# A change to a kernel

A Trainium2 kernel in raw Bass. Each change is traced through the code before it is run; then its result is given, and at the end why.

## The inputs

From the reference program:

~~~python
kernel_name = 'mk_xattn_ffn_d1_seqx_r8_d9cb2f'
~~~

The reference program's inputs, by name, type and shape:

~~~text
x: float32 [16, 128, 256]
ctx_2048: float32 [16, 128, 256]
mask_BxS2_ff1: float32 [16, 128]
L0_xattn_Wq: float32 [256, 256]
L0_xattn_bq: float32 [256]
L0_xattn_Wk: float32 [256, 256]
L0_xattn_bk: float32 [256]
L0_xattn_Wv: float32 [256, 256]
L0_xattn_bv: float32 [256]
L0_xattn_Wqf: float32 [64, 16]
L0_xattn_Wkf: float32 [64, 16]
L0_xattn_Wo: float32 [256, 256]
L0_xattn_bo: float32 [256]
L0_ffn_gate_w: float32 [256, 8]
L0_ffn_w1: float32 [8, 256, 896]
L0_ffn_w2: float32 [8, 896, 256]
L0_ffn_w3: float32 [8, 256, 896]
~~~

## The kernel

This version passes the check below. Parts that the changes do not touch are left out, as marked.

~~~python
from contextlib import ExitStack
import concourse.bass as bass
from concourse import mybir
P = 128
T, D = 2048, 256
NT = T // P
KD = D // P
NH, HD, FD = 16, 16, 64
HALF = NH * FD // KD
PAIRS = NH // 2
AUG = HD + 1
E, M = 8, 896
MB = M // P
MC = M // 2
# ... lines 15 to 20 stand in the diff
W13, W2 = KD * M, MB * D
WALL = 2 * W13 + W2
PIECE = 2 * WALL // (NT - 4)
# ... lines 24 to 28 left out
U32 = mybir.dt.uint32
ALU = mybir.AluOpType
ACT = mybir.ActivationFunctionType
AX = mybir.AxisListType
def build(nc, x, ctx, maskT, wqT, bq, wkT, bk, wvT, bv, bdq, bdk, woT, bo, gate, w1, w2, w3, out):
    bucket = nc.dram_tensor("bucket", [PAD_AT + P, ROW], F32, kind="Internal").ap()
    with ExitStack() as stack:
        def sb(name, shape, dt=F32):
            return stack.enter_context(nc.sbuf_tensor(name, shape, dt))
        def sem(name):
            return stack.enter_context(nc.semaphore(name))
        bank = [stack.enter_context(nc.psum_tensor(f"bank{i}", [P, 512], F32)) for i in range(8)]
# ... lines 41 to 44 left out
        ones = sb("ones", [P, P], BF16)
        before = sb("before", [P, P], BF16)
        expert_no = sb("expert_no", [P, E])
        expert_base = sb("expert_base", [P, E])
        token_id = sb("token_id", [P, NT], U32)
        minus_half = sb("minus_half", [P, NT])
# ... lines 51 to 56 stand in the diff
        mask_s = sb("mask_s", [P, NT])
        x_all = sb("x_all", [P, NT * D])
        c_in = sb("c_in", [P, D])
        stats = sb("stats", [P, NT, 6])
        mv = sb("mv", [P, NT, 2])
# ... lines 62 to 75 stand in the diff
        mv2 = sb("mv2", [P, 2])
        rs2 = sb("rs2", [P, 5])
        xn2 = sb("xn2", [P, D])
        rows = sb("rows", [P, 2, ROW])
        x2T = sb("x2T", [P, KD, P])
        neg_max = sb("neg_max", [P, 1])
        ex = sb("ex", [P, E])
        ex_sum = sb("ex_sum", [P, 1])
        inv_sum = sb("inv_sum", [P, 1])
        prob = sb("prob", [P, E])
        best = sb("best", [P, 8])
        best_i = sb("best_i", [P, 8], U32)
        best_f = sb("best_f", [P, 2])
        top_sum = sb("top_sum", [P, 1])
        inv_top = sb("inv_top", [P, 1])
        pick = sb("pick", [P, 2, E])
        chosen = sb("chosen", [P, E], BF16)
        counted = sb("counted", [P, E], BF16)
        slot_of = sb("slot_of", [P, E])
        picked = sb("picked", [P, 2, E])
        slot_f = sb("slot_f", [P, 2])
        slot = sb("slot", [P, 2], U32)
# ... lines 98 to 109 left out
        tab_count = sb("tab_count", [1, E], I32)
        active = sb("active", [1, ROUNDS])
        used = sb("used", [1, 2])
# ... lines 113 to 131 stand in the diff
        kv_done, kv_ready, qkv_done = sem("kv_done"), sem("kv_ready"), sem("qkv_done")
        den_step, att_ready = sem("den_step"), sem("att_ready")
        attT_done, attT_ready, proj_done = sem("attT_done"), sem("attT_ready"), sem("proj_done")
        xb_ready, x2_ready, x2_stored = sem("xb_ready"), sem("x2_ready"), sem("x2_stored")
        stats2_ready, mv2_ready, rs2_step = sem("stats2_ready"), sem("mv2_ready"), sem("rs2_step")
        xn2_ready, rows_ready = sem("xn2_ready"), sem("rows_ready")
        x2T_done, x2T_ready, logits_done = sem("x2T_done"), sem("x2T_ready"), sem("logits_done")
        max_ready, exp_ready, top_step, chosen_ready = sem("max_ready"), sem("exp_ready"), sem("top_step"), sem("chosen_ready")
        rank_done, slot_step, slot_ready, scattered = sem("rank_done"), sem("slot_step"), sem("slot_ready"), sem("scattered")
        counts_done, list_step, list_ready, pads_stored = sem("counts_done"), sem("list_step"), sem("list_ready"), sem("pads_stored")
        pad0_stored = sem("pad0_stored")
        gate_pass = sem("gate_pass")
        x_in_loaded = [sem(f"x_in_loaded{i}") for i in range(4)]
        xT_done, x_hi_ready, x_lo_ready = sem("xT_done"), sem("x_hi_ready"), sem("x_lo_ready")
        h_done, silu_ready, g_ready = sem("h_done"), sem("silu_ready"), sem("g_ready")
        gT_done, g_hi_ready, g_lo_ready = sem("gT_done"), sem("g_hi_ready"), sem("g_lo_ready")
        y_done, y_ready, y_added, meta_ready = sem("y_done"), sem("y_ready"), sem("y_added"), sem("meta_ready")
        def settle(eng):
            eng.sem_inc(gate_pass, 1)
        def steps_of_attention(eng, step, between=None):
            step(0)
            if between:
                between()
            step(1)
            step(2)
            with eng.Fori(3, NT - 3) as s:
                step(s)
            for s in range(NT - 3, NT + 3):
                step(s)
        def live(s, ahead):
            return not isinstance(s, int) or 0 <= s + ahead < NT
        def piece_of(s):
            return s - 2 if not isinstance(s, int) or 2 <= s < NT - 2 else None
# ... lines 165 to 172 left out
        def tile_live(t, ahead):
            return not isinstance(t, int) or t + ahead >= 0
        def tiles_used(eng):
            return eng.value_load(tab_used[0:1, 0:1], min_val=0, max_val=4 * ROUNDS - SURE) + SURE
        def weight_rows(e):
            return (
                (0, W13, w1[e].rearrange("(k p) m -> p k m", p=P), M),
                (W13, W13, w3[e].rearrange("(k p) m -> p k m", p=P), M),
                (2 * W13, W2, w2[e].rearrange("(k p) m -> p k m", p=P), D),
            )
# ... lines 183 to 217 stand in the diff
                    sp.dma_start(c_in[:], ctx[bass.ds((s + 1) * P, P), :]).then_inc(c_loaded, 16)
# ... lines 219 to 224 stand in the diff
                n = sp.value_load(tab_count[0:1, e:e + 1], min_val=0, max_val=T)
                done = pad0_stored if e == 0 else pads_stored
                sp.dma_start(bucket[bass.ds(n + e * CAP, P), :], pad_rows[:]).then_inc(done, 16)
            for e in range(2, E):
                sp.wait_ge(expert_ready, max(2, e - 1))
                load_expert(e)
                sp.wait_ge(raw_loaded[e % 2], 48 * (e // 2 + 1))
                sp.sem_inc(raw_ready, 1)
        @block.gpsimd
        def _(pool):
            pool.memset(pad_rows[:], 0.0).then_inc(zeroed, 1)
            pool.memset(ident[:], 0.0).then_inc(zeroed, 1)
            pool.memset(before[:], 0.0).then_inc(zeroed, 1)
# ... lines 238 to 255 left out
            def inverse_root(r, var, half, step_sem, done):
                pool.tensor_scalar(r[0], var, EPS, None, ALU.add).then_inc(step_sem, 1)
                pool.wait_ge(step_sem, done + 1)
                pool.tensor_tensor(r[1], r[0], half, ALU.pow).then_inc(step_sem, 1)
                pool.wait_ge(step_sem, done + 2)
                pool.tensor_tensor(r[2], r[1], r[1], ALU.mult).then_inc(step_sem, 1)
                pool.wait_ge(step_sem, done + 3)
                pool.tensor_tensor(r[3], r[2], r[0], ALU.mult).then_inc(step_sem, 1)
                pool.wait_ge(step_sem, done + 4)
                settle(pool)
                pool.tensor_scalar(r[2], r[3], -0.5, 1.5, ALU.mult, ALU.add).then_inc(step_sem, 1)
                pool.wait_ge(step_sem, done + 5)
                pool.tensor_tensor(r[4], r[1], r[2], ALU.mult).then_inc(step_sem, 1)
            def inverse_roots(a, b, done):
                pool.wait_ge(mv_ready, b)
                settle(pool)
                inverse_root([rs1[:, i, a:b] for i in range(5)], mv[:, a:b, 1], minus_half[:, a:b], rs1_step, done)
# ... lines 273 to 278 stand in the diff
                    pool.wait_ge(slot_ready, s - 2)
                    settle(pool)
# ... lines 281 to 286 stand in the diff
                    last = low_piece(piece * PIECE, PIECE)
                    if isinstance(s, int) and s == NT - 3:
                        last.then_inc(expert_ready, 2)
                if live(s, -1):
                    pool.wait_ge(mv2_ready, s)
                    settle(pool)
                    inverse_root([rs2[:, i:i + 1] for i in range(5)], mv2[:, 1:2], minus_half[:, 0:1], rs2_step, 6 * (s - 1))
# ... lines 294 to 302 stand in the diff
            def add(t, v):
                pool.wait_ge(y_ready, t + 1)
                if tile_live(t, -1):
                    pool.wait_ge(y_added, 16 * t)
                settle(pool)
                pool.indirect_dma_start(out=out, out_offset=bass.IndirectOffsetOnAxis(ap=meta[:, v, 0:1].bitcast(U32), axis=0),
                                        in_=y[:, v, :], in_offset=None, compute_op=ALU.add).then_inc(y_added, 16)
# ... lines 310 to 330 left out
        def _(pe):
            def transposes(s):
                pe.wait_ge(xn_ready, s + 1)
                pe.wait_ge(c_loaded, 16 * (s + 1))
                for i, src in enumerate((xn, c_in)):
                    for k in range(KD):
                        last = nc.tensor.transpose(bank[4][:, (KD * i + k) * P:(KD * i + k + 1) * P],
                                                   src[:, k * P:(k + 1) * P], ident[:])
                last.then_inc(tr_done, 1)
            def project(b, w, at, done):
                for h in range(KD):
                    for k in range(KD):
                        last = nc.tensor.matmul(bank[b][:, h * P:(h + 1) * P], w[:, k, h * P:(h + 1) * P],
                                                xcT[:, at + k, :], start=(k == 0), stop=(k == KD - 1))
                last.then_inc(done, 1)
            def query_features(h):
                for j in range(HALF // P):
# ... lines 348 to 394 stand in the diff
                        pe.wait_ge(exp_ready, s - 1)
                    for k in range(KD):
                        last = nc.tensor.transpose(bank[7][:, k * P:(k + 1) * P],
# ... lines 398 to 431 stand in the diff
            pe.wait_ge(list_ready, 6)
            def x_transposes(t, u):
                pe.wait_ge(x_in_loaded[u], 16 * (t // 4 + 1))
                for k in range(KD):
                    last = nc.tensor.transpose(bank[7][:, k * P:(k + 1) * P], x_in[:, u, k * P:(k + 1) * P], ident[:])
                last.then_inc(xT_done, 1)
            def slot_at(t):
                e = pe.value_load(tab_expert[0:1, bass.ds(t, 1)], min_val=0, max_val=E - 1)
                return e, pe.snap((e % 2) * WALL)
            def hidden(t):
                e, at = slot_at(t)
# ... lines 443 to 467 left out
            def mix(t, u):
# ... lines 469 to 472 left out
                for k in range(MB):
                    if k in (0, MC // P):
                        pe.wait_ge(g_ready, 2 * t + (1 if k == 0 else 2))
                    b, at = (4, k) if k < 4 else (5, k - 4)
                    last = nc.tensor.transpose(bank[b][:, at * P:(at + 1) * P], g[:, k * P:(k + 1) * P], ident[:])
                    if k in (3, MB - 1):
                        last.then_inc(gT_done, 1)
            x_transposes(0, 0)
            rounds_of_mixture(pe, mix)
            output(tiles_used(pe) - 1)
        @block.scalar
# ... lines 484 to 490 stand in the diff
                    last = nc.scalar.activation(dst[:, h, :], bank[b][:, h * P:(h + 1) * P], ACT.Identity,
                                                bias=bias[:, h:h + 1])
# ... lines 493 to 532 stand in the diff
                at = act.value_load(tab_row[0:1, bass.ds(t, 1)], min_val=0, max_val=PAD_AT)
                if tile_live(t, -4):
                    act.wait_ge(meta_ready, t - 3)
                act.dma_start(x_in[:, u, :], bucket[bass.ds(at, P), :]).then_inc(x_in_loaded[u], 16)
            def evacuate_x(t):
                act.wait_ge(xT_done, t + 1)
                nc.scalar.copy(x_hi[:].rearrange("p k n -> p (k n)"), bank[7][:, 0:D]).then_inc(x_hi_ready, 1)
# ... lines 540 to 557 left out
            act.wait_ge(scattered, 32 * NT)
# ... lines 559 to 569 left out
            settle(act)
        @block.vector
# ... lines 572 to 579 stand in the diff
                    nc.vector.bn_aggr(mv[:, n, :], stats[:, n, :]).then_inc(mv_ready, 1)
            def normalise(s):
                nc.vector.tensor_scalar(xn[:], x_all[:, bass.ds(s * D, D)], mv[:, bass.ds(s, 1), 0:1].rearrange("p a b -> p (a b)"),
# ... lines 583 to 671 stand in the diff
                        dve.wait_ge(x2_stored, 16 * s)
                    nc.vector.tensor_tensor(x2[:], bank[3][:, 0:D], xb[:], ALU.add).then_inc(x2_ready, 1)
                    dve.wait_ge(x2_ready, s)
                    nc.vector.bn_stats(stats2[:], x2[:]).then_inc(stats2_ready, 1)
# ... lines 676 to 687 stand in the diff
                ins.then_inc(list_step, 1)
                dve.wait_ge(list_step, done[0])
            def wide(a):
                return a.rearrange("a (o e) -> a o e", o=1).to_broadcast([1, TILES, E])
# ... lines 692 to 694 left out
            link(nc.vector.tensor_tensor(more[:], n_row[:].rearrange("a (e o) -> a e o", o=1).to_broadcast([1, E, NT]),
                                         steps[:], ALU.is_gt))
            link(nc.vector.tensor_reduce(n_tiles[:], more[:], AX.X, ALU.add))
# ... lines 698 to 723 left out
            def split_x(t, u):
# ... lines 725 to 729 left out
                nc.vector.tensor_copy(meta[:, u, :].bitcast(U32), x_in[:, u, D:ROW].bitcast(U32)).then_inc(meta_ready, 1)
            def mix(t, u):
                for c in range(2):
                    dve.wait_ge(silu_ready, 2 * t + (c + 1))
                    nc.vector.tensor_tensor(g[:, c * MC:(c + 1) * MC], bank[2 + c][:, 0:MC], silu[:, c, :],
                                            ALU.mult).then_inc(g_ready, 1)
                split_x(t + 1, (u + 1) % 4)
                for i, (b, n) in enumerate(((4, 4), (5, MB - 4))):
                    dve.wait_ge(g_hi_ready, 2 * t + (i + 1))
                    last = nc.vector.tensor_tensor(g_lo[:, 4 * i:4 * i + n, :].rearrange("p k n -> p (k n)"),
                                                   bank[b][:, 0:n * P],
                                                   g_hi[:, 4 * i:4 * i + n, :].rearrange("p k n -> p (k n)").bitcast(F32),
                                                   ALU.subtract)
                last.then_inc(g_lo_ready, 1)
                if tile_live(t, -1):
                    first = dve.value_load(tab_first[0:1, bass.ds(t, 1)], min_val=0, max_val=1)
                    with dve.If(first):
                        e = dve.value_load(tab_expert[0:1, bass.ds(t, 1)], min_val=1, max_val=E - 2)
                        dve.wait_ge(y_done, t)
                        dve.wait_ge(raw_ready, e + 2)
                        settle(dve)
                        at = dve.snap(((e + 1) % 2) * WALL)
                        for i in range(3):
                            high_piece(at + i * W13, W13)
            split_x(0, 0)
            rounds_of_mixture(dve, mix)
def kernel(**inputs):
# ... lines 757 to 759 left out
    def block_diagonal(w):
        wide = np.zeros((P, HALF), w.dtype)
# ... lines 762 to 781 left out
~~~

## The check

Each version is built for the chip and then run in the instruction-level simulator with its race detector on. The run must end, and the outputs must be finite and agree with the reference within bounds. A version can fail by a data race, a semaphore race, a deadlock, NaN or inf, wrong values, a read of memory that it has not written, or a refusal by the build. The simulator fills memory that was never written with NaN and refuses most reads of bytes that still belong to an earlier tile.

## Change 1, to the kernel above

~~~diff
--- before.py
+++ after.py
@@ -15,6 +15,7 @@
 ROW = D + 2
 CAP = T + P
 PAD_AT = E * CAP
+X_CUT = (0, 3, 7, 11, NT)
 SURE = 2 * T // P
 ROUNDS = SURE // 4 + E // 4
 TILES = 4 * ROUNDS + 2
@@ -51,6 +52,9 @@
         pad_rows = sb("pad_rows", [P, ROW])
         wq_s, wk_s, wv_s, wo_s = (sb(n, [P, KD, D]) for n in ("wq_s", "wk_s", "wv_s", "wo_s"))
         bdq_s, bdk_s = sb("bdq_s", [P, HALF]), sb("bdk_s", [P, HALF])
+        wide_halves = sb("wide_halves", [P, 4, KD, D], F32R)
+        wv_hi, wv_lo, wo_hi, wo_lo = (wide_halves[:, i] for i in range(4))
+        bdk_hi, bdk_lo = sb("bdk_hi", [P, HALF], F32R), sb("bdk_lo", [P, HALF], F32R)
         bq_s, bk_s = sb("bq_s", [P, KD]), sb("bk_s", [P, KD])
         bv_s, bo_s = sb("bv_s", [P, D]), sb("bo_s", [P, D])
         gate_s = sb("gate_s", [P, KD, E])
@@ -62,14 +66,16 @@
         rs1 = sb("rs1", [P, 5, NT])
         xn = sb("xn", [P, D])
         xcT = sb("xcT", [P, 2 * KD, P])
-        qT, kT = sb("qT", [P, KD, P]), sb("kT", [P, KD, P])
+        c_hi, c_lo = sb("c_hi", [P, KD, P], F32R), sb("c_lo", [P, KD, P], F32R)
+        qT = sb("qT", [P, KD, P])
+        kT_hi, kT_lo = sb("kT_hi", [P, KD, P], F32R), sb("kT_lo", [P, KD, P], F32R)
         v_aug = sb("v_aug", [P, NH, AUG])
         qf, kf = sb("qf", [P, NH * FD]), sb("kf", [P, NH * FD])
         kv = sb("kv", [P, PAIRS, 2 * AUG])
         den = sb("den", [P, NH])
         rden = sb("rden", [P, NH])
         att = sb("att", [P, NH, HD])
-        attT = sb("attT", [P, KD, P])
+        attT_hi, attT_lo = sb("attT_hi", [P, KD, P], F32R), sb("attT_lo", [P, KD, P], F32R)
         xb = sb("xb", [P, D])
         x2 = sb("x2", [P, D])
         stats2 = sb("stats2", [P, 6])
@@ -113,19 +119,23 @@
         tab_active = sb("tab_active", [1, ROUNDS], I32)
         tab_used = sb("tab_used", [1, 1], I32)
         meta = sb("meta", [P, 4, 2])
-        x_hi, x_lo = sb("x_hi", [P, KD, P], F32R), sb("x_lo", [P, KD, P], F32R)
-        g_hi, g_lo = sb("g_hi", [P, MB, P], F32R), sb("g_lo", [P, MB, P], F32R)
+        x_hi, x_lo = c_hi, c_lo
+        halves = wide_halves[:].rearrange("p i k d -> p (i k d)")
+        g_hi = halves[:, 0:M].rearrange("p (k n) -> p k n", n=P)
+        g_lo = halves[:, M:2 * M].rearrange("p (k n) -> p k n", n=P)
         y = x_all[:, 0:4 * D].rearrange("p (u d) -> p u d", u=4)
         silu = x_all[:, 4 * D:4 * D + M].rearrange("p (c m) -> p c m", c=2)
         g = x_all[:, 4 * D + M:4 * D + 2 * M]
         x_in = x_all[:, 4 * D + 2 * M:4 * D + 2 * M + 4 * ROW].rearrange("p (u d) -> p u d", u=4)
         x_loaded = [sem(f"x_loaded{i}") for i in range(4)]
-        att_w_loaded, out_w_loaded, c_loaded = sem("att_w_loaded"), sem("out_w_loaded"), sem("c_loaded")
+        kv_w_loaded, att_w_loaded, out_w_loaded, c_loaded = sem("kv_w_loaded"), sem("att_w_loaded"), sem("out_w_loaded"), sem("c_loaded")
+        att_halves, out_halves, c_hi_ready, c_lo_ready = sem("att_halves"), sem("out_halves"), sem("c_hi_ready"), sem("c_lo_ready")
+        kT_lo_ready, attT_lo_ready = sem("kT_lo_ready"), sem("attT_lo_ready")
         raw_loaded = [sem("raw_loaded0"), sem("raw_loaded1")]
         raw_ready, hi_ready, expert_ready = sem("raw_ready"), sem("hi_ready"), sem("expert_ready")
         consts_ready, zeroed = sem("consts_ready"), sem("zeroed")
         stats_ready, mv_ready, rs1_step, xn_ready = sem("stats_ready"), sem("mv_ready"), sem("rs1_step"), sem("xn_ready")
-        tr_done, xcT_ready = sem("tr_done"), sem("xcT_ready")
+        tr_done = sem("tr_done")
         k_done, q_done, v_done = sem("k_done"), sem("q_done"), sem("v_done")
         kT_ready, qT_ready, v_ready = sem("kT_ready"), sem("qT_ready"), sem("v_ready")
         kf_done, qf_done, kf_ready, qf_ready = sem("kf_done"), sem("qf_done"), sem("kf_ready"), sem("qf_ready")
@@ -183,35 +193,21 @@
         block = stack.enter_context(nc.Block())
         @block.sync
         def _(sp):
-            def load_expert(e):
-                for at, n, src, width in weight_rows(e):
+            def load_expert(e, parts=slice(0, 3)):
+                for at, n, src, width in weight_rows(e)[parts]:
                     dst = raw[:, (e % 2) * WALL + at:(e % 2) * WALL + at + n]
                     sp.dma_start(dst.rearrange("p (k m) -> p k m", m=width), src).then_inc(raw_loaded[e % 2], 16)
-            for i in range(4):
-                w = NT // 4 * D
-                src = x[i * (T // 4):(i + 1) * (T // 4), :].rearrange("(n p) d -> p n d", p=P)
-                sp.dma_start(x_all[:, i * w:(i + 1) * w].rearrange("p (n d) -> p n d", d=D), src).then_inc(x_loaded[i], 16)
+            for i, (a, b) in enumerate(zip(X_CUT, X_CUT[1:])):
+                src = x[a * P:b * P, :].rearrange("(n p) d -> p n d", p=P)
+                sp.dma_start(x_all[:, a * D:b * D].rearrange("p (n d) -> p n d", d=D), src).then_inc(x_loaded[i], 16)
                 if i == 0:
                     sp.dma_start(c_in[:], ctx[0:P, :]).then_inc(c_loaded, 16)
-                    for dst, src in ((wk_s, wkT), (wq_s, wqT), (wv_s, wvT)):
-                        sp.dma_start(dst[:], src.rearrange("(k p) n -> p k n", p=P)).then_inc(att_w_loaded, 16)
-                    for dst, src in ((bk_s, bk), (bq_s, bq)):
-                        sp.dma_start(dst[:], src).then_inc(att_w_loaded, 16)
-                    sp.dma_start(bv_s[:], bv.to_broadcast([P, D])).then_inc(att_w_loaded, 16)
-                    sp.dma_start(mask_s[:], maskT).then_inc(att_w_loaded, 16)
-                    for dst, src in ((bdk_s, bdk), (bdq_s, bdq)):
-                        sp.dma_start(dst[:], src).then_inc(att_w_loaded, 16)
             sp.dma_start(wo_s[:], woT.rearrange("(k p) n -> p k n", p=P)).then_inc(out_w_loaded, 16)
             sp.dma_start(gate_s[:], gate.rearrange("(k p) n -> p k n", p=P)).then_inc(out_w_loaded, 16)
             sp.dma_start(bo_s[:], bo.to_broadcast([P, D])).then_inc(out_w_loaded, 16)
-            load_expert(0)
-            load_expert(1)
             sp.wait_ge(consts_ready, 1)
             sp.dma_start(out[T:T + P, :], pad_rows[:, 0:D]).then_inc(x2_stored, 16)
             sp.dma_start(bucket[PAD_AT:PAD_AT + P, :], pad_rows[:]).then_inc(pads_stored, 16)
-            for e in range(2):
-                sp.wait_ge(raw_loaded[e], 48)
-                sp.sem_inc(raw_ready, 1)
             def step(s):
                 if live(s, 1):
                     sp.wait_ge(tr_done, s + 1)
@@ -219,6 +215,14 @@
                 if live(s, -1):
                     sp.wait_ge(x2_ready, s)
                     sp.dma_start(out[bass.ds((s - 1) * P, P), :], x2[:]).then_inc(x2_stored, 16)
+                if isinstance(s, int) and s < 3:
+                    load_expert(0 if s < 2 else 1, slice(0, 2) if s == 0 else slice(2, 3) if s == 1 else slice(1, 3))
+                    if s == 1:
+                        load_expert(1, slice(0, 1))
+                    if s == 2:
+                        for e in range(2):
+                            sp.wait_ge(raw_loaded[e], 48)
+                            sp.sem_inc(raw_ready, 1)
             steps_of_attention(sp, step)
             sp.wait_ge(list_ready, 1)
             for e in range(E):
@@ -273,6 +277,9 @@
             def low_piece(at, n):
                 return pool.tensor_tensor(w_lo[:, bass.ds(at, n)], raw[:, bass.ds(at, n)],
                                           w_hi[:, bass.ds(at, n)].bitcast(F32), ALU.subtract)
+            def low_context(s):
+                pool.wait_ge(c_hi_ready, s + 1)
+                pool.tensor_tensor(c_lo[:], xcT[:, KD:2 * KD, :], c_hi[:].bitcast(F32), ALU.subtract).then_inc(c_lo_ready, 1)
             def step(s):
                 if live(s, -3):
                     pool.wait_ge(rows_ready, s - 2)
@@ -281,6 +288,8 @@
                     for k in range(2):
                         pool.indirect_dma_start(out=bucket, out_offset=bass.IndirectOffsetOnAxis(ap=slot[:, k:k + 1], axis=0),
                                                 in_=rows[:, k, :], in_offset=None).then_inc(scattered, 16)
+                if live(s, 1):
+                    low_context(s + 1)
                 piece = piece_of(s)
                 if piece is not None:
                     pool.wait_ge(hi_ready, s - 1)
@@ -294,9 +303,10 @@
                 if live(s, 0):
                     pool.tensor_tensor(xb[:], x_all[:, bass.ds(s * D, D)], bo_s[:], ALU.add).then_inc(xb_ready, 1)
             pool.wait_ge(consts_ready, 2)
-            inverse_roots(0, 4, 0)
+            inverse_roots(0, X_CUT[1], 0)
+            low_context(0)
             pool.wait_ge(out_w_loaded, 48)
-            steps_of_attention(pool, step, lambda: inverse_roots(4, NT, 6))
+            steps_of_attention(pool, step, lambda: inverse_roots(X_CUT[1], NT, 6))
             pool.wait_ge(x2_stored, 16 * (NT + 1))
             pool.wait_ge(list_ready, 6)
             settle(pool)
@@ -348,47 +358,72 @@
                     last = nc.tensor.matmul(bank[h][:, j * P:(j + 1) * P], bdq_s[:, j * P:(j + 1) * P],
                                             qT[:, h, :], start=True, stop=True)
                 last.then_inc(qf_done, 1)
+            def halves_product(out_ap, lhs, rhs, start, stop):
+                (a_hi, a_lo), (b_hi, b_lo) = lhs, rhs
+                nc.tensor.matmul(out_ap, a_hi, b_hi, start=start, stop=False)
+                nc.tensor.matmul(out_ap, a_hi, b_lo, start=False, stop=False)
+                return nc.tensor.matmul(out_ap, a_lo, b_hi, start=False, stop=stop)
+            def read(s, js):
+                for j in js:
+                    last = nc.tensor.matmul(bank[3][:, j * 2 * AUG:(j + 1) * 2 * AUG], qf[:, j * P:(j + 1) * P],
+                                            kv[:, j, :], start=True, stop=True)
+                return last
+            def gather(s, js):
+                for j in js:
+                    last = nc.tensor.matmul(bank[2][:, j * 2 * AUG:(j + 1) * 2 * AUG], kf[:, j * P:(j + 1) * P],
+                                            v_aug[:, 2 * j:2 * j + 2, :], start=True, stop=True)
+                return last
             def step(s):
                 if live(s, 0):
-                    pe.wait_ge(xcT_ready, s + 1)
+                    pe.wait_ge(c_lo_ready, s + 1)
+                    for k in range(KD):
+                        last = halves_product(bank[6][:, 0:D], (c_hi[:, k, :], c_lo[:, k, :]),
+                                              (wv_hi[:, k, :], wv_lo[:, k, :]), k == 0, k == KD - 1)
+                    last.then_inc(v_done, 1)
                     if live(s, -1):
                         pe.wait_ge(qf_ready, 2 * s - 1)
                     project(0, wk_s, KD, k_done)
+                if live(s, -3):
+                    pe.wait_ge(chosen_ready, s - 2)
+                    if live(s, -4):
+                        pe.wait_ge(slot_ready, s - 3)
+                    nc.tensor.matmul(bank[4][:, 0:E], before[:], chosen[:], start=True, stop=False)
+                    nc.tensor.matmul(bank[4][:, 0:E], ones[:], counted[:], start=False, stop=True).then_inc(rank_done, 1)
+                if live(s, -1):
+                    pe.wait_ge(qf_ready, 2 * s)
+                    pe.wait_ge(kv_ready, 2 * s)
+                    if live(s, -2):
+                        pe.wait_ge(x2_ready, s - 1)
+                    read(s - 1, range(PAIRS // 2))
+                if live(s, 0):
+                    project(1, wq_s, 0, q_done)
                 if live(s, -2):
                     pe.wait_ge(xn2_ready, s - 1)
                     for k in range(KD):
                         last = nc.tensor.transpose(bank[7][:, k * P:(k + 1) * P], xn2[:, k * P:(k + 1) * P], ident[:])
                     last.then_inc(x2T_done, 1)
-                if live(s, -1):
-                    pe.wait_ge(qf_ready, 2 * s)
-                    pe.wait_ge(kv_ready, 2 * s)
-                    if live(s, -2):
-                        pe.wait_ge(x2_ready, s - 1)
-                    for j in range(PAIRS):
-                        last = nc.tensor.matmul(bank[3][:, j * 2 * AUG:(j + 1) * 2 * AUG], qf[:, j * P:(j + 1) * P],
-                                                kv[:, j, :], start=True, stop=True)
-                    last.then_inc(qkv_done, 1)
-                if live(s, 0):
-                    project(1, wq_s, 0, q_done)
-                if live(s, -2):
-                    pe.wait_ge(x2T_ready, s - 1)
-                    for k in range(KD):
-                        last = nc.tensor.matmul(bank[7][:, 0:E], x2T[:, k, :], gate_s[:, k, :],
-                                                start=(k == 0), stop=(k == KD - 1))
-                    last.then_inc(logits_done, 1)
-                if live(s, 0):
-                    for k in range(KD):
-                        last = nc.tensor.matmul(bank[2][:, 0:D], xcT[:, KD + k, :], wv_s[:, k, :],
-                                                start=(k == 0), stop=(k == KD - 1))
-                    last.then_inc(v_done, 1)
                 if live(s, 1):
                     if live(s, -3):
                         pe.wait_ge(slot_ready, s - 2)
                     transposes(s + 1)
-                if live(s, 0):
-                    pe.wait_ge(kT_ready, s + 1)
-                    for h in range(KD):
-                        nc.tensor.matmul(bank[5 + h][:], kT[:, h, :], bdk_s[:], start=True, stop=True).then_inc(kf_done, 1)
+                for h in range(KD):
+                    if live(s, 0):
+                        pe.wait_ge(kT_lo_ready, s + 1)
+                        pe.wait_ge(v_ready, s + 1)
+                        halves_product(bank[5 + h][:], (kT_hi[:, h, :], kT_lo[:, h, :]), (bdk_hi[:], bdk_lo[:]),
+                                       True, True).then_inc(kf_done, 1)
+                    if h == 0 and live(s, -2):
+                        pe.wait_ge(x2T_ready, s - 1)
+                        for k in range(KD):
+                            last = nc.tensor.matmul(bank[7][:, 0:E], x2T[:, k, :], gate_s[:, k, :],
+                                                    start=(k == 0), stop=(k == KD - 1))
+                        last.then_inc(logits_done, 1)
+                if live(s, -1):
+                    read(s - 1, range(PAIRS // 2, PAIRS)).then_inc(qkv_done, 1)
+                if live(s, 0):
+                    pe.wait_ge(qT_ready, s + 1)
+                    query_features(0)
+                    query_features(1)
                 if live(s, -1):
                     pe.wait_ge(att_ready, s)
                     if live(s, -2):
@@ -398,34 +433,27 @@
                                                    att[:].rearrange("p h d -> p (h d)")[:, k * P:(k + 1) * P], ident[:])
                     last.then_inc(attT_done, 1)
                 if live(s, 0):
-                    pe.wait_ge(qT_ready, s + 1)
-                    query_features(0)
-                if live(s, -1):
-                    pe.wait_ge(attT_ready, s)
+                    pe.wait_ge(kf_ready, 2 * s + 1)
+                    if live(s, -1):
+                        pe.wait_ge(kv_ready, 2 * s)
+                    gather(s, range(PAIRS // 2))
+                if live(s, -1):
+                    pe.wait_ge(attT_lo_ready, s)
+                    if isinstance(s, int) and s == 1:
+                        pe.wait_ge(out_halves, 2)
                     for k in range(KD):
-                        last = nc.tensor.matmul(bank[3][:, 0:D], attT[:, k, :], wo_s[:, k, :],
-                                                start=(k == 0), stop=(k == KD - 1))
+                        last = halves_product(bank[3][:, 0:D], (attT_hi[:, k, :], attT_lo[:, k, :]),
+                                              (wo_hi[:, k, :], wo_lo[:, k, :]), k == 0, k == KD - 1)
                     last.then_inc(proj_done, 1)
                 if live(s, 0):
-                    query_features(1)
                     pe.wait_ge(kf_ready, 2 * s + 2)
-                    pe.wait_ge(v_ready, s + 1)
-                    for j in range(PAIRS):
-                        last = nc.tensor.matmul(bank[2][:, j * 2 * AUG:(j + 1) * 2 * AUG], kf[:, j * P:(j + 1) * P],
-                                                v_aug[:, 2 * j:2 * j + 2, :], start=True, stop=True)
-                    last.then_inc(kv_done, 1)
-                if live(s, -2):
-                    pe.wait_ge(chosen_ready, s - 1)
-                    if live(s, -3):
-                        pe.wait_ge(slot_ready, s - 2)
-                    if live(s, 1):
-                        pe.wait_ge(xcT_ready, s + 2)
-                    nc.tensor.matmul(bank[4][:, 0:E], before[:], chosen[:], start=True, stop=False)
-                    nc.tensor.matmul(bank[4][:, 0:E], ones[:], counted[:], start=False, stop=True).then_inc(rank_done, 1)
+                    gather(s, range(PAIRS // 2, PAIRS)).then_inc(kv_done, 1)
             pe.wait_ge(consts_ready, 2)
             transposes(0)
-            pe.wait_ge(att_w_loaded, 144)
+            pe.wait_ge(kv_w_loaded, 64)
+            pe.wait_ge(att_w_loaded, 80)
             pe.wait_ge(out_w_loaded, 48)
+            pe.wait_ge(att_halves, 4)
             steps_of_attention(pe, step)
             pe.wait_ge(slot_ready, NT)
             nc.tensor.matmul(bank[4][:, 0:E], ones[:], counted[:], start=True, stop=True).then_inc(counts_done, 1)
@@ -484,7 +512,8 @@
         def _(act):
             def evacuate_transposes(s):
                 act.wait_ge(tr_done, s + 1)
-                nc.scalar.copy(xcT[:].rearrange("p k n -> p (k n)"), bank[4][:]).then_inc(xcT_ready, 1)
+                nc.scalar.copy(c_hi[:].rearrange("p k n -> p (k n)"), bank[4][:, KD * P:2 * KD * P])
+                nc.scalar.copy(xcT[:].rearrange("p k n -> p (k n)"), bank[4][:]).then_inc(c_hi_ready, 1)
             def add_bias(b, dst, bias, done, ready, s):
                 act.wait_ge(done, s + 1)
                 for h in range(KD):
@@ -493,40 +522,47 @@
                 last.then_inc(ready, 1)
             def step(s):
                 if live(s, 0):
-                    add_bias(0, kT, bk_s, k_done, kT_ready, s)
+                    add_bias(0, kT_hi, bk_s, k_done, kT_ready, s)
+                    add_bias(1, qT, bq_s, q_done, qT_ready, s)
                 if live(s, -2):
                     act.wait_ge(x2T_done, s - 1)
                     nc.scalar.copy(x2T[:].rearrange("p k n -> p (k n)"), bank[7][:, 0:D]).then_inc(x2T_ready, 1)
-                if live(s, 0):
-                    add_bias(1, qT, bq_s, q_done, qT_ready, s)
+                if live(s, 1):
+                    evacuate_transposes(s + 1)
                 if live(s, -2):
                     act.wait_ge(max_ready, s - 1)
                     nc.scalar.activation(ex[:], bank[7][:, 0:E], ACT.Exp, bias=neg_max[:],
                                          accum_out=ex_sum[:]).then_inc(exp_ready, 1)
-                if live(s, 1):
-                    evacuate_transposes(s + 1)
+                if live(s, 0):
+                    for h in range(KD):
+                        act.wait_ge(qf_done, 2 * s + (h + 1))
+                        nc.scalar.activation(qf[:, h * HALF:(h + 1) * HALF], bank[h][:], ACT.Relu).then_inc(qf_ready, 1)
                 if live(s, -1):
                     act.wait_ge(attT_done, s)
-                    nc.scalar.copy(attT[:].rearrange("p k n -> p (k n)"), bank[7][:, 0:D]).then_inc(attT_ready, 1)
-                if live(s, 0):
-                    act.wait_ge(qf_done, 2 * s + 1)
-                    nc.scalar.activation(qf[:, 0:HALF], bank[0][:], ACT.Relu).then_inc(qf_ready, 1)
+                    nc.scalar.copy(attT_hi[:].rearrange("p k n -> p (k n)"), bank[7][:, 0:D]).then_inc(attT_ready, 1)
                 if live(s, -2):
                     if live(s, -3):
                         act.wait_ge(scattered, 32 * (s - 2))
                     nc.scalar.copy(rows[:, :, 0:D],
                                    xn2[:].rearrange("p (o d) -> p o d", o=1).to_broadcast([P, 2, D])).then_inc(rows_ready, 1)
                 if live(s, 0):
-                    act.wait_ge(qf_done, 2 * s + 2)
-                    nc.scalar.activation(qf[:, HALF:2 * HALF], bank[1][:], ACT.Relu).then_inc(qf_ready, 1)
                     act.wait_ge(kv_done, s + 1)
                     for i in range(2):
                         lo = i * FD
                         src = bank[2][lo:lo + FD, 0:PAIRS * 2 * AUG].rearrange("p (j c) -> p j c", c=2 * AUG)
                         nc.scalar.copy(kv[lo:lo + FD, :, i * AUG:(i + 1) * AUG],
                                        src[:, :, i * AUG:(i + 1) * AUG]).then_inc(kv_ready, 1)
+            for dst, src in ((wv_s, wvT), (wk_s, wkT)):
+                act.dma_start(dst[:], src.rearrange("(k p) n -> p k n", p=P)).then_inc(kv_w_loaded, 16)
+            act.dma_start(bk_s[:], bk).then_inc(kv_w_loaded, 16)
+            act.dma_start(bdk_s[:], bdk).then_inc(att_w_loaded, 16)
+            act.dma_start(bv_s[:], bv.to_broadcast([P, D])).then_inc(kv_w_loaded, 16)
+            act.dma_start(wq_s[:], wqT.rearrange("(k p) n -> p k n", p=P)).then_inc(att_w_loaded, 16)
+            for dst, src in ((bq_s, bq), (mask_s, maskT), (bdq_s, bdq)):
+                act.dma_start(dst[:], src).then_inc(att_w_loaded, 16)
             evacuate_transposes(0)
-            act.wait_ge(att_w_loaded, 144)
+            act.wait_ge(kv_w_loaded, 64)
+            act.wait_ge(att_w_loaded, 80)
             act.wait_ge(consts_ready, 2)
             steps_of_attention(act, step)
             def load(t, u):
@@ -572,8 +608,8 @@
         def _(dve):
             def statistics(a, b):
                 for n in range(a, b):
-                    if n % 4 == 0:
-                        dve.wait_ge(x_loaded[n // 4], 16)
+                    if n in X_CUT:
+                        dve.wait_ge(x_loaded[X_CUT.index(n)], 16)
                     nc.vector.bn_stats(stats[:, n, :], x_all[:, n * D:(n + 1) * D]).then_inc(stats_ready, 1)
                 for n in range(a, b):
                     dve.wait_ge(stats_ready, n + 1)
@@ -583,89 +619,114 @@
                                         rs1[:, 4, bass.ds(s, 1)], ALU.subtract, ALU.mult).then_inc(xn_ready, 1)
             def high_piece(at, n):
                 nc.vector.tensor_copy(w_hi[:, bass.ds(at, n)], raw[:, bass.ds(at, n)]).then_inc(hi_ready, 1)
-            statistics(0, 4)
+            def split_weights(done, *weights):
+                for hi, lo, of in weights:
+                    nc.vector.tensor_copy(hi, of).then_inc(done, 1)
+                for i, (hi, lo, of) in enumerate(weights):
+                    dve.wait_ge(done, i + 1)
+                    nc.vector.tensor_tensor(lo, of, hi.bitcast(F32), ALU.subtract).then_inc(done, 1)
+            statistics(0, X_CUT[1])
             dve.wait_ge(rs1_step, 6)
             normalise(0)
             dve.wait_ge(tr_done, 1)
             normalise(1)
-            dve.wait_ge(att_w_loaded, 144)
+            dve.wait_ge(kv_w_loaded, 64)
+            dve.wait_ge(att_w_loaded, 80)
+            split_weights(att_halves, (wv_hi, wv_lo, wv_s[:]), (bdk_hi[:], bdk_lo[:], bdk_s[:]))
             dve.wait_ge(consts_ready, 2)
+            def slots(s):
+                n = 3 * (s - 3)
+                dve.wait_ge(rank_done, s - 2)
+                nc.vector.tensor_tensor(slot_of[:], bank[4][:, 0:E], expert_base[:], ALU.add).then_inc(slot_step, 1)
+                nc.vector.tensor_tensor(counted[:], counted[:], chosen[:], ALU.add)
+                dve.wait_ge(slot_step, n + 1)
+                nc.vector.tensor_tensor(picked[:], slot_of[:].rearrange("p (o e) -> p o e", o=1).to_broadcast([P, 2, E]),
+                                        pick[:], ALU.mult).then_inc(slot_step, 1)
+                dve.wait_ge(slot_step, n + 2)
+                nc.vector.tensor_reduce(slot_f[:], picked[:], AX.X, ALU.add).then_inc(slot_step, 1)
+                dve.wait_ge(slot_step, n + 3)
+                nc.vector.tensor_copy(slot[:], slot_f[:]).then_inc(slot_ready, 1)
+            def attend(s):
+                dve.wait_ge(qkv_done, s)
+                o = bank[3][:, 0:NH * AUG].rearrange("p (h c) -> p h c", c=AUG)
+                nc.vector.tensor_scalar(den[:].rearrange("p (h o) -> p h o", o=1), o[:, :, HD:AUG], 1e-8, None,
+                                        ALU.add).then_inc(den_step, 1)
+                dve.wait_ge(den_step, 2 * s - 1)
+                nc.vector.reciprocal(rden[:], den[:]).then_inc(den_step, 1)
+                dve.wait_ge(den_step, 2 * s)
+                nc.vector.tensor_tensor(att[:], o[:, :, 0:HD], rden[:].rearrange("p (h o) -> p h o", o=1).to_broadcast([P, NH, HD]),
+                                        ALU.mult).then_inc(att_ready, 1)
+            def best_two(s):
+                n = 8 * (s - 2)
+                dve.wait_ge(exp_ready, s - 1)
+                nc.vector.reciprocal(inv_sum[:], ex_sum[:]).then_inc(top_step, 1)
+                dve.wait_ge(top_step, n + 1)
+                nc.vector.tensor_scalar(prob[:], ex[:], inv_sum[:], None, ALU.mult).then_inc(top_step, 1)
+                dve.wait_ge(top_step, n + 2)
+                settle(dve)
+                nc.vector.max(best[:], prob[:]).then_inc(top_step, 1)
+                dve.wait_ge(top_step, n + 3)
+                settle(dve)
+                nc.vector.max_index(best_i[:], best[:], prob[:]).then_inc(top_step, 1)
+                nc.vector.tensor_tensor(top_sum[:], best[:, 0:1], best[:, 1:2], ALU.add).then_inc(top_step, 1)
+            def choices(s):
+                n = 8 * (s - 2)
+                dve.wait_ge(top_step, n + 4)
+                nc.vector.tensor_copy(best_f[:], best_i[:, 0:2]).then_inc(top_step, 1)
+                dve.wait_ge(top_step, n + 5)
+                nc.vector.reciprocal(inv_top[:], top_sum[:]).then_inc(top_step, 1)
+                dve.wait_ge(top_step, n + 6)
+                if live(s, -3):
+                    dve.wait_ge(slot_ready, s - 2)
+                    dve.wait_ge(scattered, 32 * (s - 2))
+                for k in range(2):
+                    last = nc.vector.tensor_scalar(pick[:, k, :], expert_no[:], best_f[:, k:k + 1], None, ALU.is_equal)
+                last.then_inc(top_step, 1)
+                dve.wait_ge(top_step, n + 7)
+                nc.vector.tensor_scalar(rows[:, :, D + 1:D + 2].rearrange("p k o -> p (k o)"), best[:, 0:2], inv_top[:], None, ALU.mult)
+                nc.vector.tensor_copy(rows[:, :, D:D + 1].rearrange("p k o -> p (k o)").bitcast(U32),
+                                      token_id[:, bass.ds(s - 2, 1)].to_broadcast([P, 2]))
+                dve.wait_ge(top_step, n + 8)
+                nc.vector.tensor_tensor(chosen[:], pick[:, 0, :], pick[:, 1, :], ALU.add).then_inc(chosen_ready, 1)
             def step(s):
+                if live(s, 0):
+                    dve.wait_ge(v_done, s + 1)
+                    nc.vector.tensor_tensor(v_aug[:, :, 0:HD], bank[6][:, 0:D].rearrange("p (h d) -> p h d", d=HD),
+                                            bv_s[:].rearrange("p (h d) -> p h d", d=HD), ALU.add).then_inc(v_ready, 1)
                 if live(s, -3):
-                    n = 3 * (s - 3)
-                    dve.wait_ge(rank_done, s - 2)
-                    nc.vector.tensor_tensor(slot_of[:], bank[4][:, 0:E], expert_base[:], ALU.add).then_inc(slot_step, 1)
-                    nc.vector.tensor_tensor(counted[:], counted[:], chosen[:], ALU.add)
-                    dve.wait_ge(slot_step, n + 1)
-                    nc.vector.tensor_tensor(picked[:], slot_of[:].rearrange("p (o e) -> p o e", o=1).to_broadcast([P, 2, E]),
-                                            pick[:], ALU.mult).then_inc(slot_step, 1)
-                    dve.wait_ge(slot_step, n + 2)
-                    nc.vector.tensor_reduce(slot_f[:], picked[:], AX.X, ALU.add).then_inc(slot_step, 1)
-                    dve.wait_ge(slot_step, n + 3)
-                    nc.vector.tensor_copy(slot[:], slot_f[:]).then_inc(slot_ready, 1)
-                if live(s, -1):
-                    dve.wait_ge(qkv_done, s)
-                    o = bank[3][:, 0:NH * AUG].rearrange("p (h c) -> p h c", c=AUG)
-                    nc.vector.tensor_scalar(den[:].rearrange("p (h o) -> p h o", o=1), o[:, :, HD:AUG], 1e-8, None,
-                                            ALU.add).then_inc(den_step, 1)
-                    dve.wait_ge(den_step, 2 * s - 1)
-                    nc.vector.reciprocal(rden[:], den[:]).then_inc(den_step, 1)
-                    dve.wait_ge(den_step, 2 * s)
-                    nc.vector.tensor_tensor(att[:], o[:, :, 0:HD], rden[:].rearrange("p (h o) -> p h o", o=1).to_broadcast([P, NH, HD]),
-                                            ALU.mult).then_inc(att_ready, 1)
-                if live(s, -2):
-                    dve.wait_ge(logits_done, s - 1)
-                    nc.vector.tensor_reduce(neg_max[:], bank[7][:, 0:E], AX.X, ALU.max, negate=True).then_inc(max_ready, 1)
-                if live(s, 0):
-                    dve.wait_ge(v_done, s + 1)
-                    nc.vector.tensor_tensor(v_aug[:, :, 0:HD], bank[2][:, 0:D].rearrange("p (h d) -> p h d", d=HD),
-                                            bv_s[:].rearrange("p (h d) -> p h d", d=HD), ALU.add).then_inc(v_ready, 1)
+                    slots(s)
+                if live(s, 0):
+                    dve.wait_ge(kT_ready, s + 1)
+                    for h in range(KD):
+                        last = nc.vector.scalar_tensor_tensor(out=kT_lo[:, h, :], in0=bank[0][:, h * P:(h + 1) * P],
+                                                              scalar=bk_s[:, h:h + 1], in1=kT_hi[:, h, :].bitcast(F32),
+                                                              op0=ALU.add, op1=ALU.subtract)
+                    last.then_inc(kT_lo_ready, 1)
+                piece = piece_of(s)
+                if piece is not None:
+                    dve.wait_ge(raw_ready, 1 if isinstance(s, int) and s == 2 else 2)
+                    high_piece(piece * PIECE, PIECE)
                 if live(s, 2):
                     dve.wait_ge(tr_done, s + 2)
-                    if isinstance(s, int) and s == 2:
+                    if isinstance(s, int) and s + 2 == X_CUT[1]:
                         dve.wait_ge(rs1_step, 12)
                     normalise(s + 2)
-                piece = piece_of(s)
-                if piece is not None:
-                    if isinstance(s, int) and s == 2:
-                        dve.wait_ge(raw_ready, 2)
-                    high_piece(piece * PIECE, PIECE)
-                if live(s, 0):
-                    for h in range(KD):
+                for h in range(KD):
+                    if live(s, 0):
                         dve.wait_ge(kf_done, 2 * s + (h + 1))
                         nc.vector.tensor_scalar(kf[:, h * HALF:(h + 1) * HALF], bank[5 + h][:], 0.0,
                                                 mask_s[:, bass.ds(s, 1)], ALU.max, ALU.mult).then_inc(kf_ready, 1)
+                    if h == 0 and live(s, -2):
+                        dve.wait_ge(logits_done, s - 1)
+                        nc.vector.tensor_reduce(neg_max[:], bank[7][:, 0:E], AX.X, ALU.max, negate=True).then_inc(max_ready, 1)
+                if live(s, -1):
+                    attend(s)
                 if live(s, -2):
-                    n = 8 * (s - 2)
-                    dve.wait_ge(exp_ready, s - 1)
-                    nc.vector.reciprocal(inv_sum[:], ex_sum[:]).then_inc(top_step, 1)
-                    dve.wait_ge(top_step, n + 1)
-                    nc.vector.tensor_scalar(prob[:], ex[:], inv_sum[:], None, ALU.mult).then_inc(top_step, 1)
-                    dve.wait_ge(top_step, n + 2)
-                    settle(dve)
-                    nc.vector.max(best[:], prob[:]).then_inc(top_step, 1)
-                    dve.wait_ge(top_step, n + 3)
-                    settle(dve)
-                    nc.vector.max_index(best_i[:], best[:], prob[:]).then_inc(top_step, 1)
-                    nc.vector.tensor_tensor(top_sum[:], best[:, 0:1], best[:, 1:2], ALU.add).then_inc(top_step, 1)
-                    dve.wait_ge(top_step, n + 4)
-                    nc.vector.tensor_copy(best_f[:], best_i[:, 0:2]).then_inc(top_step, 1)
-                    dve.wait_ge(top_step, n + 5)
-                    nc.vector.reciprocal(inv_top[:], top_sum[:]).then_inc(top_step, 1)
-                    dve.wait_ge(top_step, n + 6)
-                    if live(s, -3):
-                        dve.wait_ge(slot_ready, s - 2)
-                        dve.wait_ge(scattered, 32 * (s - 2))
-                    for k in range(2):
-                        last = nc.vector.tensor_scalar(pick[:, k, :], expert_no[:], best_f[:, k:k + 1], None, ALU.is_equal)
-                    last.then_inc(top_step, 1)
-                    dve.wait_ge(top_step, n + 7)
-                    nc.vector.tensor_scalar(rows[:, :, D + 1:D + 2].rearrange("p k o -> p (k o)"), best[:, 0:2], inv_top[:], None, ALU.mult)
-                    nc.vector.tensor_copy(rows[:, :, D:D + 1].rearrange("p k o -> p (k o)").bitcast(U32),
-                                          token_id[:, bass.ds(s - 2, 1)].to_broadcast([P, 2]))
-                    dve.wait_ge(top_step, n + 8)
-                    nc.vector.tensor_tensor(chosen[:], pick[:, 0, :], pick[:, 1, :], ALU.add).then_inc(chosen_ready, 1)
-                if live(s, -1):
+                    best_two(s)
+                if live(s, -1):
+                    dve.wait_ge(attT_ready, s)
+                    nc.vector.tensor_tensor(attT_lo[:].rearrange("p k n -> p (k n)"), bank[7][:, 0:D],
+                                            attT_hi[:].rearrange("p k n -> p (k n)").bitcast(F32), ALU.subtract).then_inc(attT_lo_ready, 1)
                     dve.wait_ge(proj_done, s)
                     dve.wait_ge(xb_ready, s)
                     if live(s, -2):
@@ -676,12 +737,19 @@
                     dve.wait_ge(stats2_ready, s)
                     settle(dve)
                     nc.vector.bn_aggr(mv2[:], stats2[:]).then_inc(mv2_ready, 1)
+                if live(s, -2):
+                    choices(s)
+                if live(s, -1):
                     dve.wait_ge(rs2_step, 6 * s)
                     if live(s, -2):
                         dve.wait_ge(rows_ready, s - 1)
                     nc.vector.tensor_scalar(xn2[:], x2[:], mv2[:, 0:1], rs2[:, 4:5],
                                             ALU.subtract, ALU.mult).then_inc(xn2_ready, 1)
-            steps_of_attention(dve, step, lambda: statistics(4, NT))
+            def between():
+                statistics(X_CUT[1], NT)
+                dve.wait_ge(out_w_loaded, 48)
+                split_weights(out_halves, (wo_hi, wo_lo, wo_s[:]))
+            steps_of_attention(dve, step, between)
             done = [0]
             def link(ins):
                 done[0] += 1
~~~

### Trace

1. The diff, in order.
- Constants: `X_CUT = (0, 3, 7, 11, NT)`, with NT = 16.
- SBUF: new `wide_halves`, `bdk_hi/lo`, `c_hi/lo`, `kT_hi/lo`, `attT_hi/lo`. `x_hi, x_lo` and `g_hi, g_lo` become aliases.
- Semaphores: `kv_w_loaded`, `att_halves`, `out_halves`, `c_hi_ready`, `c_lo_ready`, `kT_lo_ready`, `attT_lo_ready` are added. `xcT_ready` goes.
- SP: attention weight loads leave; expert loads and both first `raw_ready` increments move into `step`.
- Pool: `low_context` is added and the root ranges change.
- PE: V goes to bank 6, some products are split into halves, `read` and `gather` are cut in two, and rank moves by one step.
- ACT: weight loads are added, `c_hi` is written beside `xcT`, and the order changes.
- DVE: weight splits, `kT_lo` and `attT_lo` are added, the step is reordered, and `raw_ready` is waited for with 1 at s = 2, otherwise 2.

2. Load counts. `kv_w_loaded` receives wv, wk, bk and bv: 4 × 16 = 64. `att_w_loaded` receives bdk, wq, bq, mask and bdq: 5 × 16 = 80. The waits are 64 and 80. `out_w_loaded` has three loads, 48. These close.

3. `X_CUT`. Statistics 0..2 give mv_ready 3, then `inverse_roots(0, 3, 0)` gives rs1_step 6. DVE normalises tiles 0 and 1 before the steps and tile 2 in step 0. Tile 3 comes in step 1, where `s + 2 == X_CUT[1]` waits for 12, produced by Pool between steps 0 and 1. DVE runs `statistics(3, NT)` before its step 1, so Pool's wait for mv_ready 16 is met.

4. Context halves. Is `c_lo` overwritten while PE reads it? `low_context(s + 1)` waits for `c_hi_ready` s+2, which ACT gives after `tr_done` s+2. PE issues `transposes(s + 1)` after the V product and both projections of s, and the Trainium skill's TensorE page states that matmuls complete in program order. That also closes `c_hi` and `xcT`. Pool's reads for tile s are finished because PE waited for `c_lo_ready` s+1 before V.

5. Bank 6. V of s writes it after PE waited for `kf_ready` 2s at the end of step s-1, which covers DVE's read of the features. `kf` of s writes it after `v_ready` s+1. Closed.

6. Banks 0 and 1. `project(0)` waits for `qf_ready` 2s-1, and `kT_lo_ready` s was waited for in the previous step. `project(1)` follows `qf_ready` 2s. `query_features(0)` comes after `kT_lo_ready` s+1, so DVE's read of bank 0 is over; DVE itself starts only at `kT_ready` s+1, after ACT's read. `scalar_tensor_tensor` has one PSUM tensor input, one SBUF tensor input and an SBUF pointer scalar, all from partition 0. Legal.

7. Banks 2, 3, 4 and 7.
- Bank 2: `gather` waits for `kv_ready` 2s.
- Bank 3: `read` waits for `x2_ready` s-1, and the projection follows `att_ready` s.
- Bank 4: rank follows `c_lo_ready` s+1 and `slot_ready` s-3, and `transposes(s + 1)` waits for `slot_ready` s-2.
- Bank 7: logits follow `x2T_ready`, attT transposes follow `exp_ready` s-1, and the next x2T follows PE's wait for `attT_lo_ready`.

No overlap.

8. Weight splits. `att_halves` gets hi, hi, lo, lo = 4, and PE waits for 4. `out_halves` gets 2 in `between`, and PE waits for 2 at s = 1. The last PE reads of `wide_halves` precede the `gT_done` that gates `g_hi`; `g_lo` follows `g_hi_ready`. The span is 2048 elements against 2 × 896 used. Closed.

9. Space. Growth per partition is 8192 − 7168 (the old g halves) + 4096 + 1024 + 1024 = 7168 bytes. Lines with table buffers are left out, so the total cannot be formed.

10. Expert loads. Step 0 loads expert 0 parts 0 and 1, step 1 loads expert 0 part 2 and expert 1 part 0, and step 2 loads expert 1 parts 1 and 2. Each `raw_loaded` reaches 48. The sizes are right; can the increments be reached?

11. SP, step by step. In each of steps 0 to 2 SP first runs `sp.wait_ge(tr_done, s + 1)`, then `sp.wait_ge(x2_ready, s)` when `live(s, -1)`, then the new block.
- s = 0: `live(0, -1)` is false; loads are issued.
- s = 1: waits for tr_done 2 and x2_ready 1, then loads.
- s = 2: waits for tr_done 3 and `x2_ready` 2, then issues the loads, waits for `raw_loaded`, and only then runs `sp.sem_inc(raw_ready, 1)`.

12. Who brings `x2_ready` to 2? DVE increments it once per step with `live(s, -1)`, at `nc.vector.tensor_tensor(x2[:], bank[3]...).then_inc(x2_ready, 1)`. Step 1 gives 1 and step 2 gives 2, as DVE's own `dve.wait_ge(x2_ready, s)` confirms. The value 2 needs DVE's step 2 to reach the x2 add.

13. DVE, step 2, in order: V evacuation; `slots` is skipped (`live(2, -3)` is false); `kT_lo`; then the piece. `piece_of(2)` has 2 <= 2 < 14 and returns 0, so `dve.wait_ge(raw_ready, 1 ...)` runs with the value 1. The features, `attend(2)`, `attT_lo` and the x2 add all stand after it.

14. Does any other line raise `raw_ready` earlier? The removed block had done so before SP's `steps_of_attention`. The remaining increment, in `for e in range(2, E)`, stands after SP's steps. With `raw_ready` at 0, DVE stays at the piece, `x2_ready` stays at 1, and SP stays in front of its increment. The cycle is closed: SP needs x2_ready 2 from DVE, and DVE needs raw_ready 1 from SP. DMA timing plays no part.

15. Is step 2 reached? DVE steps 0 and 1 have no piece (`piece_of` gives None). x2_ready 1 in step 1 depends on PE's projection, `out_halves` and `xb_ready` 1, all supplied. SP's step 1 then passes. The other engines reach step 2 and stop behind DVE: PE at `kf_ready`, Pool at `hi_ready` 1.

16. Weighing. Banks and halves showed no race, and the space total stays open. The moved `raw_ready` increments form a wait cycle between SP and DVE in step 2 that is certain on every schedule. The forecast is a deadlock in the third attention step.

Verdict before the run: it deadlocks (chance of passing: 3 in 100).

### Result

The version deadlocked.

~~~text
DeadlockException: Deadlock detected!
simulate(): machine quiescent with 24 timeline(s) still parked — deadlock:
  core 0 I-1928: parked on SemWait { wait: SyncWait { sync_type: semaphore, id: 140, ant_name: Some("att_ready"), wait_mode: sem_ge_imm, wait_value: Some(2), wait_reg: None }, receive_overhead_ns: 12 }
  core 0 I-364: parked on SemWait { wait: SyncWait { sync_type: semaphore, id: 117, ant_name: Some("hi_ready"), wait_mode: sem_ge_imm, wait_value: Some(1), wait_reg: None }, receive_overhead_ns: 35 }
  core 0 I-5026: parked on SemWait { wait: SyncWait { sync_type: semaphore, id: 155, ant_name: Some("max_ready"), wait_mode: sem_ge_imm, wait_value: Some(1), wait_reg: None }, receive_overhead_ns: 8 }
[cut]
~~~

## Trying a fix

Steps 11 to 14 found this. The cut message shows the followers in step 2: PE at `att_ready` 2 (not `kf_ready`, as step 15 has it), Pool at `hi_ready` 1, ACT at `max_ready` 1. All three need DVE past the piece; the DVE and SP lines are not shown.

~~~diff
--- before.py
+++ after.py
@@ -213,7 +213,4 @@
                     sp.wait_ge(tr_done, s + 1)
                     sp.dma_start(c_in[:], ctx[bass.ds((s + 1) * P, P), :]).then_inc(c_loaded, 16)
-                if live(s, -1):
-                    sp.wait_ge(x2_ready, s)
-                    sp.dma_start(out[bass.ds((s - 1) * P, P), :], x2[:]).then_inc(x2_stored, 16)
                 if isinstance(s, int) and s < 3:
                     load_expert(0 if s < 2 else 1, slice(0, 2) if s == 0 else slice(2, 3) if s == 1 else slice(1, 3))
@@ -224,4 +221,7 @@
                             sp.wait_ge(raw_loaded[e], 48)
                             sp.sem_inc(raw_ready, 1)
+                if live(s, -1):
+                    sp.wait_ge(x2_ready, s)
+                    sp.dma_start(out[bass.ds((s - 1) * P, P), :], x2[:]).then_inc(x2_stored, 16)
             steps_of_attention(sp, step)
             sp.wait_ge(list_ready, 1)
~~~

In step 2 SP now needs only `tr_done` 3, which PE gives in step 1, and its own loads before it raises `raw_ready`. DVE passes the piece and reaches the x2 add; `x2_stored` 32 comes from the pad store and SP's step 1. Load counts, bytes and space are unchanged. The remaining risk is a fault in later steps or the mixture that the deadlock hid, perhaps resting on a left-out line. Chance of passing: 85 in 100.

The patched version passed the check.

The run confirms that `raw_ready` can be raised in step 2 and that no second fault that the check can find stood behind the deadlock; the patched version was not run on a chip. The patch cures the fault and keeps the loads inside the steps. SP's store of tile 1 now stands behind both `raw_loaded` waits. The x2 add of DVE's step 3 waits for that store at `x2_stored` 48, but it depended on expert 1's load already: the piece of step 3 stands before it and waits for `raw_ready` 2.

## Why change 1 failed

The deciding rule comes from the code: each engine runs its stream in order, and no other increment can satisfy either wait. Before the change SP raised `raw_ready` twice ahead of `steps_of_attention`, where no wait on a result of DVE's steps stood in front of it. A chip would hang too; not run.

The trace in hindsight. The forecast of a deadlock in the third attention step was right, and steps 11 to 14 decided it.

Step 15 is false in "PE at `kf_ready`", as the try says: `kT_lo` is produced ahead of the piece, so PE gets through the feature products and stops at `pe.wait_ge(att_ready, s)`. Its "Pool at `hi_ready` 1" is confirmed.

Step 8 rested on left-out lines for what gates `g_hi` against the last reads of `wide_halves`. Step 9's growth of 7168 bytes recounts correctly, and the build reaching simulation settles the open space total. The patched version keeps the bank, split and alias code of steps 4 to 8 and passed, so those closings are not contradicted.

To carry over. When semaphore increments are moved from before a loop into one of its steps, list the waits now in front of them and check that each one can be met without anything that the consumer does only after its own wait on that semaphore, directly or through another engine.
